# A change to a kernel

A Trainium2 kernel in raw Bass. Each change is traced through the code before it is run; then its result is given, and at the end why.

## The inputs

From the reference program:

~~~python
kernel_name = 'mk_seq_preln_d1_jaxref_r4_1eb070'
_drawn_inputs = setup_inputs
def setup_inputs(seed: int=0):
    np.random.seed(seed)
    _w = jnp.asarray
    def _L0_attn_setup():
        import jax, jax.numpy as jnp
        import numpy as np
        import math
        B, N, E, D = (4, 2048, 256, 64)
        key = jax.random.key(seed)
        kx, kq, kk, kv, ko = jax.random.split(key, 5)
        x = jax.random.normal(kx, (B, N, E), dtype=jnp.float32)
        wq = jnp.sign(jax.random.normal(kq, (D, E), dtype=jnp.float32)) / math.sqrt(E)
        wk = jnp.sign(jax.random.normal(kk, (D, E), dtype=jnp.float32)) / math.sqrt(E)
        wv = jnp.sign(jax.random.normal(kv, (D, E), dtype=jnp.float32)) / math.sqrt(E)
        wo = jnp.sign(jax.random.normal(ko, (E, D), dtype=jnp.float32)) / math.sqrt(D)
        return {'x': x, 'wq': wq, 'wk': wk, 'wv': wv, 'wo': wo}
    _L0_attn_in = _L0_attn_setup()
    def _L0_ffn_setup():
        import jax, jax.numpy as jnp
        import numpy as np
        from jax import lax
        H = 256
        E = 8
        E_MLP = E - 4
        TOP_K = 2
        I = 128
        KC = 4
        SHARED_SCALE = 1.0
        key = jax.random.key(seed)
        ks = jax.random.split(key, 8)
        B, S = (4, 1024)
        s_h = 1.0 / np.sqrt(H)
        s_i = 1.0 / np.sqrt(I)
        return {'hidden_states': jax.random.normal(ks[0], (B, S, H), dtype=jnp.float32), 'Wr': jax.random.normal(ks[1], (H, E), dtype=jnp.float32) * s_h, 'router_bias': jnp.zeros((E,), dtype=jnp.float32), 'Wg': jax.random.normal(ks[2], (E_MLP, H, I), dtype=jnp.float32) * s_h, 'Wu': jax.random.normal(ks[3], (E_MLP, H, I), dtype=jnp.float32) * s_h, 'Wd': jax.random.normal(ks[4], (E_MLP, I, H), dtype=jnp.float32) * s_i, 'conv_w': jax.random.normal(ks[5], (KC, 1, H), dtype=jnp.float32) * (1.0 / np.sqrt(KC)), 'conv_b': jnp.zeros((H,), dtype=jnp.float32)}
    _L0_ffn_in = _L0_ffn_setup()
    _d = {'L0_attn_x': _L0_attn_in['x'], 'L0_attn_wq': _L0_attn_in['wq'], 'L0_attn_wk': _L0_attn_in['wk'], 'L0_attn_wv': _L0_attn_in['wv'], 'L0_attn_wo': _L0_attn_in['wo'], 'L0_ffn_Wr': _L0_ffn_in['Wr'], 'L0_ffn_router_bias': _L0_ffn_in['router_bias'], 'L0_ffn_Wg': _L0_ffn_in['Wg'], 'L0_ffn_Wu': _L0_ffn_in['Wu'], 'L0_ffn_Wd': _L0_ffn_in['Wd'], 'L0_ffn_conv_w': _L0_ffn_in['conv_w'], 'L0_ffn_conv_b': _L0_ffn_in['conv_b']}
    _x0 = _d['L0_attn_x']
    _d['L0_attn_x'] = jax.random.normal(jax.random.fold_in(jax.random.key(seed), 1), (8, 2048, 256), dtype=_x0.dtype)
    del _x0
    return _d
def setup_inputs(seed=0):
    import zlib
    import numpy as np
    out = dict(_drawn_inputs(seed))
    spreads = {'L0_ffn_router_bias': (0.0, 0.8), 'L0_ffn_conv_b': (0.0, 0.8)}
    factors = {'L0_ffn_Wr': 8.0,
     'L0_ffn_Wg': 8.0,
     'L0_ffn_Wu': 8.0,
     'L0_ffn_Wd': 8.0,
     'L0_ffn_conv_w': 8.0}
    for name, (base, spread) in spreads.items():
        noise = np.random.default_rng([zlib.crc32(name.encode()), seed]).standard_normal(out[name].shape)
        drawn = base * np.exp(spread * noise) if base else spread * noise
        out[name] = jnp.asarray(drawn.astype(out[name].dtype))
    for name, factor in factors.items():
        out[name] = (out[name] * factor).astype(out[name].dtype)
    return out
~~~

## The kernel

This version passes the check below. Parts that the changes do not touch are left out, as marked.

~~~python
import math
from contextlib import ExitStack
import concourse.bass as bass
from concourse import mybir
F32 = mybir.dt.float32
F32R = mybir.dt.float32r
U32 = mybir.dt.uint32
ALU = mybir.AluOpType
ACT = mybir.ActivationFunctionType
AXX = mybir.AxisListType.X
P = 128
LAG = {"I": -1, "L": 0, "A": 1, "X": 4, "B": 5, "R": 6, "C": 7, "Y": 8}
UNROLL = 4
EPS_LN = 1e-5
EPS_W = 1e-9
class Step:
    def __init__(self, r, s, groups):
        self.r, self.s, self.groups = r, s, groups
    def on(self, stage):
        return 0 <= UNROLL * self.r + self.s - LAG[stage] < self.groups
    def was_on(self, stage):
        return 0 <= UNROLL * self.r + self.s - 1 - LAG[stage] < self.groups
    def later(self, stage, n):
        return UNROLL * self.r + self.s - LAG[stage] >= n
    def first(self, stage):
        return (self.s - LAG[stage]) % UNROLL == 0
    def last(self, stage):
        return (self.s - LAG[stage]) % UNROLL == UNROLL - 1
    def group(self, stage):
        return UNROLL * self.r + (self.s - LAG[stage])
    def slot(self, stage, n):
        return (self.s - LAG[stage]) % n
    def before(self, stage, per=1, extra=0):
        n = UNROLL * self.r + self.s - LAG[stage]
        return per * min(max(n, 0), self.groups) + extra
# ... lines 36 to 38 left out
    def chains(self, per=1, extra=0):
        k = (self.s - LAG["B"] - 1) // UNROLL + 1
        return per * min(max(self.r + k, 0), self.groups // UNROLL) + extra
    def chain(self):
        return self.first("B") and self.on("B")
GU_BANK = [k % 3 for k in range(8)]
def program(nc, x, wq, wkT, wvT, woT, wr, rbias, wg, wu, wd, convwb, cw_rows, out):
    T, H = x.shape
    D = wq.shape[0]
    NE = wr.shape[1]
    EM, _, I = wg.shape
    KC = convwb.shape[1] - 1
    HC = H // P
    TG = 4
    GT = TG * P
    NG = T // GT
    SCALE = math.sqrt(3.0 / D)
    assert D == 64 and I == P and HC == 2 and NG % UNROLL == 0
    ROUNDS = (NG + max(LAG.values())) // UNROLL
# ... lines 58 to 60 left out
    with ctx:
        def sb(name, shape, dt=F32):
            return ctx.enter_context(nc.sbuf_tensor(name, shape, dt))
        def bank(name):
            return ctx.enter_context(nc.psum_tensor(name, [P, 512], F32))
        def sem(name):
            return ctx.enter_context(nc.semaphore(name))
        wq_sb = sb("wq_sb", [D, H])
        wkT_sb = sb("wkT_sb", [P, HC, D])
        wvT_sb = sb("wvT_sb", [P, HC, D])
        woT_sb = sb("woT_sb", [D, H])
        wr_sb = sb("wr_sb", [P, HC, NE])
# ... lines 73 to 78 left out
        ident = sb("ident", [P, P])
# ... lines 80 to 89 left out
        rstd1 = sb("rstd1", [P, TG])
        shift1 = sb("shift1", [P, TG])
        xn = sb("xn", [P, 2, TG, H])
        xnT_hi = sb("xnT_hi", [P, 4, HC, GT], F32R)
        xnT_lo = sb("xnT_lo", [P, 4, HC, GT], F32R)
        gram = sb("gram", [P, 4, P])
        p1 = sb("p1", [P, HC, D])
        et = sb("et", [D, D])
        ff = sb("ff", [D, H])
        m_hi = sb("m_hi", [P, HC, H], F32R)
        m_lo = sb("m_lo", [P, HC, H], F32R)
        acc = sb("acc", [P, 4, TG, H])
        stats2 = sb("stats2", [P, TG, 6])
        mv2 = sb("mv2", [P, TG, 2])
# ... lines 104 to 107 left out
        PAD = KC - 1
# ... lines 109 to 139 left out
        ps_gram = bank("ps_gram")
        ps_gu = [bank(f"ps_gu{k}") for k in range(3)]
        ps_y = [bank(f"ps_y{h}") for h in range(2)]
        ps_sh = [bank(f"ps_sh{k}") for k in range(2)]
        w_loaded = sem("w_loaded")
        xa_loaded = [sem(f"xa_loaded{k}") for k in range(2)]
        acc_loaded = [sem(f"acc_loaded{k}") for k in range(4)]
        out_stored = [sem(f"out_stored{k}") for k in range(4)]
        cw_stored = sem("cw_stored")
# ... lines 149 to 164 left out
        gramT_done, gramT_out = sem("gramT_done"), sem("gramT_out")
        p1_done, p1_out = sem("p1_done"), sem("p1_out")
        et_done, et_out = sem("et_done"), sem("et_out")
        f_done, f_out = sem("f_done"), sem("f_out")
        m_done, mhi_out, mlo_out = sem("m_done"), sem("mhi_out"), sem("mlo_out")
        xnT_done = sem("xnT_done")
        xnThi_ready = sem("xnThi_ready")
        xnTlo_ready = sem("xnTlo_ready")
        attn_done = sem("attn_done")
# ... lines 174 to 195 left out
        hid_ready = sem("hid_ready")
# ... lines 197 to 205 left out
        y_done = sem("y_done")
        out_ready = sem("out_ready")
        CT = HC * PAD
        N_LOADS = 7 + 2 * EM + 1
        NSPLIT = 3
        def steps(body):
            for r in range(ROUNDS):
                for s in range(UNROLL):
                    body(Step(r, s, NG))
        block = ctx.enter_context(nc.Block())
        @block.sync
        def _(sp):
            def load_x(st):
                if st.later("I", 2):
                    sp.wait_ge(xn_ready, st.before("I", TG, -TG))
                sp.dma_start(xa[:, st.slot("I", 2)], x_rows[:, bass.ds(st.group("I") * TG, TG), :])\
                    .then_inc(xa_loaded[st.slot("I", 2)], 16)
            load_x(Step(0, -1, NG))
            load_x(Step(0, 0, NG))
            sp.dma_start(wq_sb[:, :], wq).then_inc(w_loaded, 16)
            sp.dma_start(wkT_sb[:, :, :], wkT.rearrange("(c p) d -> p c d", p=P)).then_inc(w_loaded, 16)
            sp.dma_start(wvT_sb[:, :, :], wvT.rearrange("(c p) d -> p c d", p=P)).then_inc(w_loaded, 16)
            sp.dma_start(woT_sb[:, :], woT).then_inc(w_loaded, 16)
            sp.dma_start(wr_sb[:, :, :], wr.rearrange("(c p) e -> p c e", p=P)).then_inc(w_loaded, 16)
            sp.dma_start(conv_w[:, :, :], convwb.rearrange("(c p) k -> p c k", p=P)).then_inc(w_loaded, 16)
            sp.dma_start(bias8[:, :], rbias.partition_broadcast(P)).then_inc(w_loaded, 16)
            for e in range(EM):
                sp.dma_start(wg_st[:, e], wg[e].rearrange("(c p) i -> p c i", p=P)).then_inc(w_loaded, 16)
                sp.dma_start(wu_st[:, e], wu[e].rearrange("(c p) i -> p c i", p=P)).then_inc(w_loaded, 16)
            sp.dma_start(wd_st, wd.rearrange("e i n -> i e n")).then_inc(w_loaded, 16)
            def body(st):
                if st.on("I") and st.group("I") >= 2:
                    load_x(st)
                if st.on("Y"):
                    k = st.slot("Y", 4)
                    for h in range(2):
                        sp.wait_ge(out_ready, st.before("Y", 2, h + 1))
                        sp.dma_start(out_rows[:, bass.ds(st.group("Y") * TG + 2 * h, 2), :],
                                     acc[:, k, 2 * h:2 * h + 2]).then_inc(out_stored[k], 16)
                if st.on("R"):
                    k = st.slot("R", 2)
                    rows = cw_rows[bass.ds(st.group("R"), 1)]
                    sp.wait_ge(cwT_ready, st.before("R", 1, 1))
                    sp.dma_start(rows.rearrange("a e (t n) -> (a e t) n", t=TG), cwT[:, :]).then_inc(cw_stored, 16)
                    sp.wait_ge(cw_stored, st.before("R", 16, 16))
                    if st.before("R") < 2:
                        sp.wait_ge(whi_ready, NSPLIT)
                        sp.wait_ge(wlo_ready, NSPLIT)
                    sp.dma_start(cwb[:, k].rearrange("p e n -> p (e n)"),
                                 rows.rearrange("a e n -> (a e n)").partition_broadcast(P))\
                        .then_inc(cwb_loaded[k], 16)
                if st.on("X"):
                    k = st.slot("X", 4)
                    if st.later("X", 4):
                        sp.wait_ge(out_stored[k], st.uses("X", 4, 32))
                    sp.dma_start(acc[:, k], x_rows[:, bass.ds(st.group("X") * TG, TG), :])\
                        .then_inc(acc_loaded[k], 16)
            steps(body)
            for k in range(4):
                sp.wait_ge(out_stored[k], 32 * (NG // 4))
            sp.wait_ge(cw_stored, 16 * NG)
        @block.tensor
        def _(pe):
            def three(dst, a_hi, a_lo, b_hi, b_lo, start, stop):
                nc.tensor.matmul(dst, a_hi, b_hi, start=start, stop=False, skip_group_check=True)
                nc.tensor.matmul(dst, a_hi, b_lo, start=False, stop=False, skip_group_check=True)
                return nc.tensor.matmul(dst, a_lo, b_hi, start=False, stop=stop, skip_group_check=True)
            def gate_up(st, k):
                e, w = divmod(k, 2)
                q = st.slot("C", 2)
                if k == 0:
                    pe.wait_ge(x2Tlo_ready, st.before("C", HC, HC))
                if k >= 3:
                    ke, kw = divmod(k - 3, 2)
                    pe.wait_ge((gate_ready, hid_ready)[kw], st.before("C", EM, ke + 1))
                else:
                    ke, kw = divmod((6, 7, 5)[k], 2)
                    if st.later("C", 1):
                        pe.wait_ge((gate_ready, hid_ready)[kw], st.before("C", EM, ke + 1 - EM))
                for c in range(HC):
                    last = three(ps_gu[GU_BANK[k]][:, :], wgu_hi[:, w, e, c], wgu_lo[:, w, e, c],
                                 x2T_hi[:, q, c], x2T_lo[:, q, c], c == 0, c == HC - 1)
                last.then_inc(gu_done, 1)
            def down(st, stage, e):
                pe.wait_ge(hidlo_ready[e % 2], st.before(stage, EM // 2, e // 2 + 1))
                q = e % 2
                for h in range(2):
                    for k in range(2):
                        tok = slice((2 * h + k) * P, (2 * h + k + 1) * P)
                        last = three(ps_y[h][:, k * H:(k + 1) * H], hid_hi[:, q, tok], hid_lo[:, q, tok],
                                     wd_hi[:, e], wd_lo[:, e], False, e == EM - 1)
                    if h == 0 and e == EM - 1:
                        last.then_inc(y_done, 1)
                last.then_inc(down_done, 1)
            def conv_transpose(st):
                pe.wait_ge(conv_ready, st.before("C", CT, CT))
                if st.later("C", 1):
                    pe.wait_ge(out_ready, st.before("C", 2))
                for h in range(2):
                    for k in range(2):
                        t = 2 * h + k
                        for c in range(HC):
                            at = k * H + c * P
                            last = nc.tensor.matmul(ps_y[h][:, at:at + P], conv[:, c, t * P:(t + 1) * P],
                                                    ident[:, :], is_transpose=True, start=(at == 0), stop=False,
                                                    skip_group_check=True)
                last.then_inc(conv_moved, 1)
            def gram_matrix(st):
                pe.wait_ge(xn_ready, st.before("A", TG, TG))
                if st.first("A") and st.chain():
                    pe.wait_ge(mlo_out, st.chains(1, 1))
                q = st.slot("A", 2)
                for t in range(TG):
                    start = st.first("A") and t == 0
                    stop = st.last("A") and t == TG - 1
                    nc.tensor.matmul(ps_gram[:, 0:H], xn[:, q, t, 0:P], xn[:, q, t, :], start=start, stop=stop,
                                     skip_group_check=True)
                    last = nc.tensor.matmul(ps_gram[:, H:H + P], xn[:, q, t, P:H], xn[:, q, t, P:H],
                                            start=False, stop=stop, skip_group_check=True)
                last.then_inc(gram_done, 1)
            def xn_transpose(st, c):
                pe.wait_ge(xn_ready, st.before("A", TG, TG))
                if c == 1 and st.on("R"):
                    pe.wait_ge(cwT_ready, st.before("R", 1, 1))
                elif st.on("B"):
                    pe.wait_ge(x1_ready, st.before("B", 2, 2 - c))
                elif st.later("A", 1):
                    pe.wait_ge(xnTlo_ready, st.before("A", HC, c - 1))
                for t in range(TG):
                    last = nc.tensor.transpose(ps_sh[c][:, t * P:(t + 1) * P],
                                               xn[:, st.slot("A", 2), t, c * P:(c + 1) * P], ident[:, :])
                last.then_inc(xnT_done, 1)
            def x2_transpose(st, c):
                if st.was_on("A"):
                    pe.wait_ge(xnTlo_ready, st.before("A", HC, c - 1))
                elif c == 0:
                    pe.wait_ge(x1_ready, st.before("B", 2))
                else:
                    pe.wait_ge(cwT_ready, st.before("R"))
                for t in range(TG):
                    if c == 0:
                        pe.wait_ge(x2_ready, st.before("R", TG, t + 1))
                    last = nc.tensor.transpose(ps_sh[c][:, t * P:(t + 1) * P],
                                               x2[:, st.slot("R", 2), t, c * P:(c + 1) * P], ident[:, :])
                last.then_inc(x2T_done, 1)
            def router(st):
                pe.wait_ge(x2T_ready, st.before("R", HC, HC))
                pe.wait_ge(x2Tlo_ready, st.before("R", HC, 1))
                b, q = ps_sh[0], st.slot("R", 2)
                for t in range(TG):
                    for c in range(HC):
                        last = nc.tensor.matmul(b[:, t * NE:(t + 1) * NE],
                                                x2T[:, q, c, PAD + t * P:PAD + (t + 1) * P], wr_sb[:, c],
                                                start=(c == 0), stop=(c == HC - 1))
                last.then_inc(router_done, 1)
            def attention(st, h):
                if h == 0 and st.chain():
                    pe.wait_ge(mlo_out, st.chains(1, 1))
                if h == 0 and st.on("R"):
                    pe.wait_ge(x2Tlo_ready, st.before("R", HC, HC))
                elif h == 0:
                    pe.wait_ge(xnTlo_ready, st.before("A", HC))
                elif st.on("R"):
                    pe.wait_ge(logits_ready, st.before("R", 1, 1))
                else:
                    pe.wait_ge(xnTlo_ready, st.before("A", HC, -1))
                if h == 0:
                    pe.wait_ge(xnTlo_ready, st.before("B", HC, HC))
                b, q = ps_sh[1 - h], st.slot("B", 4)
                for k in range(2):
                    tok = slice((2 * h + k) * P, (2 * h + k + 1) * P)
                    for c in range(HC):
                        last = three(b[:, k * H:(k + 1) * H], xnT_hi[:, q, c, tok], xnT_lo[:, q, c, tok],
                                     m_hi[:, c], m_lo[:, c], c == 0, c == HC - 1)
                last.then_inc(attn_done, 1)
            def weights_transpose(st):
                pe.wait_ge(cw_ready, st.before("R", 1, 1))
                if st.on("B"):
                    pe.wait_ge(x1_ready, st.before("B", 2, 1))
                else:
                    pe.wait_ge(x2Tlo_ready, st.before("R", HC, HC))
                nc.tensor.transpose(ps_sh[1][0:EM * TG, 0:P],
                                    cw[:, st.slot("R", 2), 0:EM].rearrange("p e t -> p (e t)"), ident[:, :])\
                    .then_inc(cwT_done, 1)
# ... lines 390 to 392 left out
            def chain_p1(st):
                pe.wait_ge(gramT_out, st.chains(1, 1))
                for m, blocks in enumerate((((0, 0), (3, 1)), ((1, 0), (2, 1)))):
                    for n, (b, c) in enumerate(blocks):
                        last = nc.tensor.matmul(ps_gram[:, m * D:(m + 1) * D], gram[:, b], wvT_sb[:, c],
                                                start=(n == 0), stop=(n == len(blocks) - 1))
                last.then_inc(p1_done, 1)
            def chain_et(st):
                pe.wait_ge(p1_out, st.chains(1, 1))
                for c in range(HC):
                    last = nc.tensor.matmul(ps_gram[0:D, 0:D], p1[:, c], wkT_sb[:, c], start=(c == 0),
                                            stop=(c == HC - 1))
                last.then_inc(et_done, 1)
            def chain_f(st):
                nc.tensor.matmul(ps_gram[0:D, 0:H], et[:, :], woT_sb[:, :], start=True, stop=True).then_inc(f_done, 1)
            def chain_m(st):
                pe.wait_ge(f_out, st.chains(1, 1))
                for c in range(HC):
                    last = nc.tensor.matmul(ps_gram[:, c * H:(c + 1) * H], wq_sb[:, c * P:(c + 1) * P], ff[:, :],
                                            start=True, stop=True)
                last.then_inc(m_done, 1)
            pe.wait_ge(ident_ready, 1)
            def body(st):
                c_on, y_on, r_on, a_on, b_on, m_on = (st.on("C"), st.on("Y"), st.on("R"), st.on("A"), st.on("B"),
                                                      st.chain())
                if b_on and st.before("B") == 0:
                    pe.wait_ge(w_loaded, 16 * N_LOADS)
                if c_on and st.before("C") == 0:
                    pe.wait_ge(wlo_ready, NSPLIT)
# ... lines 422 to 438 left out
                if r_on:
                    router(st)
                if m_on:
                    pe.wait_ge(et_out, st.chains(1, 1))
                if c_on:
                    gate_up(st, 3)
                if m_on:
                    chain_f(st)
                if c_on:
                    gate_up(st, 4)
                if m_on:
                    chain_m(st)
                if c_on:
                    conv_transpose(st)
                    down(st, "C", 0)
# ... lines 454 to 462 left out
                    gate_up(st, 6)
                    down(st, "C", 1)
                    gate_up(st, 7)
                if a_on and not r_on:
                    xn_transpose(st, 0)
                    xn_transpose(st, 1)
                if a_on:
# ... lines 470 to 480 left out
        def _(act):
            def copy(dst, src, scale=1.0):
                return nc.scalar.activation(dst, src, ACT.Copy, scale=scale)
            def silu(st, e):
                act.wait_ge(gu_done, st.before("C", 2 * EM, 2 * e + 1))
                if st.later("C", 1) or e > 1:
                    act.wait_ge(hid_ready, st.before("C", EM, e - 1))
                nc.scalar.activation(gate[:, e % 2], ps_gu[GU_BANK[2 * e]][:, :], ACT.Silu)\
                    .then_inc(gate_ready, 1)
            def hid_high(st, e):
                act.wait_ge(hid_ready, st.before("C", EM, e + 1))
                if st.later("C", 1) or e > 1:
                    act.wait_ge(down_done, st.before("C", EM, e - 1))
                copy(hid_hi[:, e % 2], hid[:, e % 2]).then_inc(hidhi_ready, 1)
            def x2T_out(st, c):
# ... lines 496 to 504 left out
                copy(x2T_hi[:, q, c], ps_sh[c][:, :]).then_inc(x2Thi_ready, 1)
            def chain_copy(st, done, count, pairs, out_sem, scale=1.0):
                act.wait_ge(done, count)
                for dst, src in pairs:
                    copy(dst, src, scale).then_inc(out_sem, 1)
            def split_weights():
                act.wait_ge(w_loaded, 16 * N_LOADS)
                copy(wgu_hi[:, 0].rearrange("p e c i -> p (e c i)"), wg_st.rearrange("p e c i -> p (e c i)"))\
                    .then_inc(whi_ready, 1)
                copy(wgu_hi[:, 1].rearrange("p e c i -> p (e c i)"), wu_st.rearrange("p e c i -> p (e c i)"))\
                    .then_inc(whi_ready, 1)
                copy(wd_hi[:, :, :], wd_st).then_inc(whi_ready, 1)
            def xnT_high(st, c):
                act.wait_ge(xnT_done, st.before("A", HC, c + 1))
                copy(xnT_hi[:, st.slot("A", 4), c], ps_sh[c][:, :]).then_inc(xnThi_ready, 1)
            def norm1(st):
                q = st.slot("L", 2)
                act.wait_ge(shift1_ready, st.before("L", 1, 1))
                if st.later("L", 2):
                    act.wait_ge(gram_done, st.before("L", 1, -1))
                    act.wait_ge(xnT_done, st.before("L", HC, -HC))
                for t in range(TG):
                    nc.scalar.activation(xn[:, q, t], xa[:, q, t], ACT.Identity, bias=shift1[:, t:t + 1],
                                         scale=rstd1[:, t:t + 1]).then_inc(xn_ready, 1)
            def norm2(st):
                q = st.slot("B", 2)
                act.wait_ge(shift2_ready, st.before("B", 1, 1))
                if st.later("B", 2):
                    act.wait_ge(relu_added, st.before("B", 1, -1))
                    act.wait_ge(x2T_done, st.before("B", HC, -HC))
                for t in range(TG):
                    nc.scalar.activation(x2[:, q, t], acc[:, st.slot("B", 4), t], ACT.Identity,
                                         bias=shift2[:, t:t + 1], scale=rstd2[:, t:t + 1]).then_inc(x2_ready, 1)
            def body(st):
# ... lines 539 to 556 left out
                if c_on:
                    silu(st, 1)
                if m_on:
                    chain_copy(st, et_done, st.chains(1, 1), [(et[:, :], ps_gram[0:D, 0:D])], et_out)
                if r_on:
                    act.wait_ge(router_done, st.before("R", 1, 1))
                    if st.later("R", 1):
                        act.wait_ge(enx_ready, st.before("R"))
                    copy(logits[:, :], ps_sh[0][:, 0:TG * NE]).then_inc(logits_ready, 1)
                if m_on:
                    chain_copy(st, f_done, st.chains(1, 1), [(ff[:, :], ps_gram[0:D, 0:H])], f_out, SCALE)
                if c_on:
                    hid_high(st, 0)
                if m_on:
                    chain_copy(st, m_done, st.chains(1, 1),
                               [(m_hi[:, :, :], ps_gram[:, :].rearrange("p (c n) -> p c n", c=HC))], mhi_out)
                if c_on:
                    silu(st, 2)
                    q = st.slot("C", 2)
                    for t in range(TG):
                        act.wait_ge(ident_added, st.before("C", TG, t + 1))
                        nc.scalar.activation(x2[:, q, t], x2[:, q, t], ACT.Relu, scale=cw[:, q, EM + 3, t:t + 1])\
                            .then_inc(relu_ready, 1)
                    hid_high(st, 1)
                if r_on:
                    q = st.slot("R", 2)
                    act.wait_ge(x2T_ready, st.before("R", HC, HC))
                    if st.later("R", 1):
                        act.wait_ge(conv_moved, st.before("R"))
# ... lines 586 to 594 left out
                if r_on:
                    act.wait_ge(cwT_done, st.before("R", 1, 1))
                    if st.later("R", 1):
                        act.wait_ge(cw_stored, st.before("R", 16))
                    copy(cwT[:, :], ps_sh[1][0:EM * TG, 0:P]).then_inc(cwT_ready, 1)
                if st.on("A") and r_on:
                    xnT_high(st, 0)
                if c_on:
                    hid_high(st, 3)
                if st.on("A") and r_on:
                    xnT_high(st, 1)
                if st.on("B"):
                    norm2(st)
            steps(body)
        @block.vector
        def _(dve):
            v = nc.vector
# ... lines 612 to 614 left out
            def hidden(st, e):
                dve.wait_ge(gatew_ready, st.before("C", EM, e + 1))
                dve.wait_ge(gu_done, st.before("C", 2 * EM, 2 * e + 2))
                if st.later("C", 1) or e > 1:
                    dve.wait_ge(hidlo_ready[e % 2], st.before("C", EM // 2, e // 2))
                v.tensor_tensor(hid[:, e % 2], ps_gu[GU_BANK[2 * e + 1]][:, :], gate[:, e % 2], ALU.mult)\
                    .then_inc(hid_ready, 1)
# ... lines 622 to 660 left out
            RT = 12 + 2 * TG
            def flat(t):
                return t.rearrange("p t e -> p (t e)")
            def route(st):
                q = st.slot("R", 2)
                issued = [0]
                def after():
                    dve.wait_ge(rt, st.before("R", RT, issued[0]))
                def done(ins):
                    issued[0] += 1
                    ins.then_inc(rt, 1)
                dve.wait_ge(enx_ready, st.before("R", 1, 1))
                done(v.tensor_scalar(den[:, :], enx[:, :], 1.0, None, ALU.add))
                after()
                done(v.reciprocal(flat(score[:, :, :]), den[:, :]))
                after()
                done(v.tensor_tensor(biased[:, :, :], score[:, :, :],
                                     bias8[:, :].unsqueeze(1).broadcast_to([P, TG, NE]), ALU.add))
                turn(rt, st.before("R", RT, issued[0]))
                for t in range(TG):
                    done(v.max(top8[:, t], biased[:, t]))
                turn(rt, st.before("R", RT, issued[0]))
                for t in range(TG):
                    done(v.max_index(idx8[:, t], top8[:, t], biased[:, t]))
                after()
                done(v.tensor_copy(idxf[:, :, :], idx8[:, :, 0:2]))
                after()
                for n in range(2):
                    done(v.tensor_tensor(hot[:, n], iota_f[:, :].unsqueeze(1).broadcast_to([P, TG, NE]),
                                         idxf[:, :, n:n + 1].broadcast_to([P, TG, NE]), ALU.is_equal))
                after()
                done(v.tensor_tensor(chosen[:, :, :], hot[:, 0], hot[:, 1], ALU.add))
                after()
                done(v.tensor_tensor(raw[:, :, :], chosen[:, :, :], score[:, :, :], ALU.mult))
                after()
                done(v.tensor_reduce(wsum[:, :], raw[:, :, :], AXX, ALU.add))
                after()
                done(v.tensor_scalar(wsum_eps[:, :], wsum[:, :], EPS_W, None, ALU.add))
                after()
                done(v.reciprocal(winv[:, :], wsum_eps[:, :]))
                after()
                if st.later("R", 2):
                    dve.wait_ge(relu_ready, st.before("R", TG, -TG))
                    dve.wait_ge(cwT_done, st.before("R", 1, -1))
                v.tensor_tensor(cw[:, q].rearrange("p e t -> p t e"), raw[:, :, :],
                                winv[:, :].unsqueeze(2).broadcast_to([P, TG, NE]), ALU.mult).then_inc(cw_ready, 1)
                dve.wait_ge(cw_ready, st.before("R", 1, 1))
                done(v.tensor_tensor(coef[:, q], cw[:, q, EM], cw[:, q, EM + 2], ALU.add))
                assert issued[0] == RT
            def x2T_low(st, c):
                q = st.slot("R", 2)
                dve.wait_ge(x2Thi_ready, st.before("R", HC, c + 1))
                v.tensor_tensor(x2T_lo[:, q, c], ps_sh[c][:, :], x2T_hi[:, q, c].bitcast(F32), ALU.subtract)\
                    .then_inc(x2Tlo_ready, 1)
            def split_weights():
                dve.wait_ge(w_loaded, 16 * N_LOADS)
                dve.wait_ge(whi_ready, NSPLIT)
                for hi, lo, full in ((wgu_hi[:, 0].rearrange("p e c i -> p (e c i)"),
                                      wgu_lo[:, 0].rearrange("p e c i -> p (e c i)"),
                                      wg_st.rearrange("p e c i -> p (e c i)")),
                                     (wgu_hi[:, 1].rearrange("p e c i -> p (e c i)"),
                                      wgu_lo[:, 1].rearrange("p e c i -> p (e c i)"),
                                      wu_st.rearrange("p e c i -> p (e c i)")),
                                     (wd_hi[:, :, :], wd_lo[:, :, :], wd_st)):
                    v.tensor_tensor(lo, full, hi.bitcast(F32), ALU.subtract).then_inc(wlo_ready, 1)
            def output(st, h):
                k = st.slot("Y", 4)
# ... lines 728 to 734 left out
            def body(st):
# ... lines 736 to 771 left out
                        v.scalar_tensor_tensor(a, x2[:, q, t], coef[:, q, t:t + 1], a, ALU.mult, ALU.add)\
                            .then_inc(ident_added, 1)
                if m_on:
                    dve.wait_ge(mhi_out, st.chains(1, 1))
                    v.tensor_tensor(m_lo[:, :, :], ps_gram[:, :].rearrange("p (c n) -> p c n", c=HC),
                                    m_hi[:, :, :].bitcast(F32), ALU.subtract).then_inc(mlo_out, 1)
                if c_on:
                    dve.wait_ge(relu_ready, st.before("C", TG, TG))
                    k = st.slot("C", 4)
                    v.tensor_tensor(acc[:, k], acc[:, k], x2[:, st.slot("C", 2)], ALU.add).then_inc(relu_added, 1)
# ... lines 782 to 791 left out
                    route(st)
                if c_on:
                    hidden(st, 3)
                if st.on("A"):
                    for c in range(HC):
                        q = st.slot("A", 4)
                        if not r_on:
                            dve.wait_ge(xnT_done, st.before("A", HC, c + 1))
                            v.tensor_copy(xnT_hi[:, q, c], ps_sh[c][:, :]).then_inc(xnThi_ready, 1)
                        dve.wait_ge(xnThi_ready, st.before("A", HC, c + 1))
                        v.tensor_tensor(xnT_lo[:, q, c], ps_sh[c][:, :], xnT_hi[:, q, c].bitcast(F32), ALU.subtract)\
                            .then_inc(xnTlo_ready, 1)
            dve.wait_ge(iota_ready, 1)
            v.tensor_copy(iota_f[:, :], iota_u[:, :]).then_inc(iotaf_ready, 1)
            dve.wait_ge(iotaf_ready, 1)
            steps(body)
        @block.gpsimd
        def _(pool):
            g = nc.gpsimd
            g.memset(ident[:, :], 0.0).then_inc(zeroed, 1)
            pool.wait_ge(zeroed, 1)
            g.affine_select(out=ident[:, :], in_=ident[:, :], compare_op=ALU.not_equal, fill=1.0, base=0,
                            pattern=[[-1, P]], channel_multiplier=1).then_inc(ident_ready, 1)
            g.iota(iota_u[:, :], pattern=[[1, NE]], base=0, channel_multiplier=0).then_inc(iota_ready, 1)
            g.memset(half_neg[:, :], -0.5).then_inc(const_ready, 1)
            g.memset(inv_e[:, :], math.exp(-1.0)).then_inc(const_ready, 1)
            g.memset(eps_ln[:, :], EPS_LN).then_inc(const_ready, 1)
            g.memset(zero4[:, :], 0.0).then_inc(const_ready, 1)
            pool.wait_ge(const_ready, 4)
            def norm_factors(mv, negm, rstd, shift, aggr, aggr_n, veps, veps_n, rstd_ready, rstd_n, ready):
                pool.wait_ge(aggr, aggr_n)
                g.tensor_tensor(mv[:, :, 1], mv[:, :, 1], eps_ln[:, :], ALU.add).then_inc(veps, 1)
                g.tensor_tensor(negm[:, :], zero4[:, :], mv[:, :, 0], ALU.subtract).then_inc(veps, 1)
                pool.wait_ge(veps, veps_n)
                g.tensor_tensor(rstd[:, :], mv[:, :, 1], half_neg[:, :], ALU.pow).then_inc(rstd_ready, 1)
                pool.wait_ge(rstd_ready, rstd_n)
                g.tensor_tensor(shift[:, :], negm[:, :], rstd[:, :], ALU.mult).then_inc(ready, 1)
            def norm1_factors(st):
                if st.on("L"):
                    if st.later("L", 1):
                        pool.wait_ge(xn_ready, st.before("L", TG))
                    norm_factors(mv1, negm1, rstd1, shift1, aggr1, st.before("L", TG, TG), veps1,
                                 st.before("L", 2, 2), rstd1_ready, st.before("L", 1, 1), shift1_ready)
            def gate_weight(st, e):
                q = st.slot("C", 2)
                if e == 0:
                    pool.wait_ge(cwb_loaded[q], st.uses("C", 2, 16, 16))
                pool.wait_ge(gate_ready, st.before("C", EM, e + 1))
                g.tensor_tensor(gate[:, e % 2], gate[:, e % 2], cwb[:, q, e], ALU.mult).then_inc(gatew_ready, 1)
            def hid_low(st, e):
                pool.wait_ge(hidhi_ready, st.before("C", EM, e + 1))
                g.tensor_tensor(hid_lo[:, 1], hid[:, 1], hid_hi[:, 1].bitcast(F32), ALU.subtract)\
                    .then_inc(hidlo_ready[1], 1)
            def body(st):
                c_on, r_on = st.on("C"), st.on("R")
                if not c_on:
                    norm1_factors(st)
                if c_on:
                    gate_weight(st, 0)
                    gate_weight(st, 1)
                if r_on:
                    pool.wait_ge(logits_ready, st.before("R", 1, 1))
                    g.tensor_tensor(enx[:, :], inv_e[:, :], logits[:, :], ALU.pow).then_inc(enx_ready, 1)
                if c_on:
                    gate_weight(st, 2)
                    hid_low(st, 1)
                    norm1_factors(st)
                    gate_weight(st, 3)
                if st.on("B"):
                    if st.later("B", 1):
                        pool.wait_ge(x2_ready, st.before("B", TG))
                    norm_factors(mv2, negm2, rstd2, shift2, aggr2, st.before("B", TG, TG), veps2,
                                 st.before("B", 2, 2), rstd2_ready, st.before("B", 1, 1), shift2_ready)
                if c_on:
                    hid_low(st, 3)
            steps(body)
def kernel(**inputs):
# ... lines 869 to 873 left out
    B, N, H = a["attn_x"].shape
    KC = a["ffn_conv_w"].shape[0]
    EM = a["ffn_Wg"].shape[0]
# ... lines 877 to 890 left out
    for name, v in laid_out.items():
        v = np.ascontiguousarray(v)
        arrays[f"in_{name}"] = v
        args.append(nc.dram_tensor(f"in_{name}", v.shape, mybir.dt.from_np(v.dtype), kind="ExternalInput").ap())
    group = 4 * P
    args.append(nc.dram_tensor("cw_rows", (B * N // group, EM, group), F32, kind="Internal").ap())
    args.append(nc.dram_tensor("out_0", (B * N, H), F32, kind="ExternalOutput").ap())
# ... lines 898 to 901 left out
~~~

## The check

Each version is built for the chip and then run in the instruction-level simulator with its race detector on. The run must end, and the outputs must be finite and agree with the reference within bounds. A version can fail by a data race, a semaphore race, a deadlock, NaN or inf, wrong values, a read of memory that it has not written, or a refusal by the build. The simulator fills memory that was never written with NaN and refuses most reads of bytes that still belong to an earlier tile.

## Change 1, to the kernel above

~~~diff
--- before.py
+++ after.py
@@ -9,7 +9,7 @@
 ACT = mybir.ActivationFunctionType
 AXX = mybir.AxisListType.X
 P = 128
-LAG = {"I": -1, "L": 0, "A": 1, "X": 4, "B": 5, "R": 6, "C": 7, "Y": 8}
+LAG = {"I": -1, "L": 0, "A": 1, "Q": 2, "X": 4, "B": 5, "R": 6, "C": 7, "Y": 8}
 UNROLL = 4
 EPS_LN = 1e-5
 EPS_W = 1e-9
@@ -66,6 +66,7 @@
         def sem(name):
             return ctx.enter_context(nc.semaphore(name))
         wq_sb = sb("wq_sb", [D, H])
+        wq2 = sb("wq2", [P, HC, 2 * D], F32R)
         wkT_sb = sb("wkT_sb", [P, HC, D])
         wvT_sb = sb("wvT_sb", [P, HC, D])
         woT_sb = sb("woT_sb", [D, H])
@@ -90,14 +91,15 @@
         rstd1 = sb("rstd1", [P, TG])
         shift1 = sb("shift1", [P, TG])
         xn = sb("xn", [P, 2, TG, H])
-        xnT_hi = sb("xnT_hi", [P, 4, HC, GT], F32R)
-        xnT_lo = sb("xnT_lo", [P, 4, HC, GT], F32R)
+        xnT_hi = sb("xnT_hi", [P, 2, HC, GT], F32R)
+        xnT_lo = sb("xnT_lo", [P, 2, HC, GT], F32R)
         gram = sb("gram", [P, 4, P])
         p1 = sb("p1", [P, HC, D])
-        et = sb("et", [D, D])
-        ff = sb("ff", [D, H])
-        m_hi = sb("m_hi", [P, HC, H], F32R)
-        m_lo = sb("m_lo", [P, HC, H], F32R)
+        et = sb("et", [D, 2, D])
+        f1 = sb("f1", [P, H], F32R)
+        f2 = sb("f2", [P, H], F32R)
+        q1 = sb("q1", [P, 4, GT], F32R)
+        q2 = sb("q2", [P, 4, GT], F32R)
         acc = sb("acc", [P, 4, TG, H])
         stats2 = sb("stats2", [P, TG, 6])
         mv2 = sb("mv2", [P, TG, 2])
@@ -142,6 +144,7 @@
         ps_y = [bank(f"ps_y{h}") for h in range(2)]
         ps_sh = [bank(f"ps_sh{k}") for k in range(2)]
         w_loaded = sem("w_loaded")
+        wq_loaded = sem("wq_loaded")
         xa_loaded = [sem(f"xa_loaded{k}") for k in range(2)]
         acc_loaded = [sem(f"acc_loaded{k}") for k in range(4)]
         out_stored = [sem(f"out_stored{k}") for k in range(4)]
@@ -165,8 +168,11 @@
         gramT_done, gramT_out = sem("gramT_done"), sem("gramT_out")
         p1_done, p1_out = sem("p1_done"), sem("p1_out")
         et_done, et_out = sem("et_done"), sem("et_out")
-        f_done, f_out = sem("f_done"), sem("f_out")
-        m_done, mhi_out, mlo_out = sem("m_done"), sem("mhi_out"), sem("mlo_out")
+        f_done, fhi_out, flo_out = sem("f_done"), sem("fhi_out"), sem("flo_out")
+        wqT_done, wqhi_out, wqlo_out = sem("wqT_done"), sem("wqhi_out"), sem("wqlo_out")
+        q_done = sem("q_done")
+        qhi_ready = sem("qhi_ready")
+        qlo_ready = sem("qlo_ready")
         xnT_done = sem("xnT_done")
         xnThi_ready = sem("xnThi_ready")
         xnTlo_ready = sem("xnTlo_ready")
@@ -206,7 +212,7 @@
         y_done = sem("y_done")
         out_ready = sem("out_ready")
         CT = HC * PAD
-        N_LOADS = 7 + 2 * EM + 1
+        N_LOADS = 6 + 2 * EM + 1
         NSPLIT = 3
         def steps(body):
             for r in range(ROUNDS):
@@ -222,7 +228,7 @@
                     .then_inc(xa_loaded[st.slot("I", 2)], 16)
             load_x(Step(0, -1, NG))
             load_x(Step(0, 0, NG))
-            sp.dma_start(wq_sb[:, :], wq).then_inc(w_loaded, 16)
+            sp.dma_start(wq_sb[:, :], wq).then_inc(wq_loaded, 16)
             sp.dma_start(wkT_sb[:, :, :], wkT.rearrange("(c p) d -> p c d", p=P)).then_inc(w_loaded, 16)
             sp.dma_start(wvT_sb[:, :, :], wvT.rearrange("(c p) d -> p c d", p=P)).then_inc(w_loaded, 16)
             sp.dma_start(woT_sb[:, :], woT).then_inc(w_loaded, 16)
@@ -280,7 +286,9 @@
                     pe.wait_ge((gate_ready, hid_ready)[kw], st.before("C", EM, ke + 1))
                 else:
                     ke, kw = divmod((6, 7, 5)[k], 2)
-                    if st.later("C", 1):
+                    if k == 2 and st.was_on("Q"):
+                        pe.wait_ge(qlo_ready, st.before("Q"))
+                    elif st.later("C", 1):
                         pe.wait_ge((gate_ready, hid_ready)[kw], st.before("C", EM, ke + 1 - EM))
                 for c in range(HC):
                     last = three(ps_gu[GU_BANK[k]][:, :], wgu_hi[:, w, e, c], wgu_lo[:, w, e, c],
@@ -313,7 +321,7 @@
             def gram_matrix(st):
                 pe.wait_ge(xn_ready, st.before("A", TG, TG))
                 if st.first("A") and st.chain():
-                    pe.wait_ge(mlo_out, st.chains(1, 1))
+                    pe.wait_ge(flo_out, st.chains(1, 1))
                 q = st.slot("A", 2)
                 for t in range(TG):
                     start = st.first("A") and t == 0
@@ -331,6 +339,8 @@
                     pe.wait_ge(x1_ready, st.before("B", 2, 2 - c))
                 elif st.later("A", 1):
                     pe.wait_ge(xnTlo_ready, st.before("A", HC, c - 1))
+                elif c == 1:
+                    pe.wait_ge(wqlo_out, 1)
                 for t in range(TG):
                     last = nc.tensor.transpose(ps_sh[c][:, t * P:(t + 1) * P],
                                                xn[:, st.slot("A", 2), t, c * P:(c + 1) * P], ident[:, :])
@@ -358,9 +368,30 @@
                                                 x2T[:, q, c, PAD + t * P:PAD + (t + 1) * P], wr_sb[:, c],
                                                 start=(c == 0), stop=(c == HC - 1))
                 last.then_inc(router_done, 1)
+            def wq_transpose():
+                pe.wait_ge(wq_loaded, 16)
+                for c in range(HC):
+                    last = nc.tensor.transpose(ps_sh[1][:, c * D:(c + 1) * D], wq_sb[:, c * P:(c + 1) * P],
+                                               ident[0:D, 0:D])
+                last.then_inc(wqT_done, 1)
+            def q_project(st):
+                if st.before("Q") == 0:
+                    pe.wait_ge(wqlo_out, 1)
+                pe.wait_ge(xnTlo_ready, st.before("Q", HC, HC))
+                if st.on("C"):
+                    pe.wait_ge(hid_ready, st.before("C", EM, 3))
+                else:
+                    pe.wait_ge(qlo_ready, st.before("Q"))
+                q = st.slot("Q", 2)
+                for c in range(HC):
+                    nc.tensor.matmul(ps_gu[2][:, :], wq2[:, c], xnT_hi[:, q, c], start=(c == 0), stop=False,
+                                     skip_group_check=True)
+                    last = nc.tensor.matmul(ps_gu[2][:, :], wq2[:, c], xnT_lo[:, q, c], start=False,
+                                            stop=(c == HC - 1), skip_group_check=True)
+                last.then_inc(q_done, 1)
             def attention(st, h):
                 if h == 0 and st.chain():
-                    pe.wait_ge(mlo_out, st.chains(1, 1))
+                    pe.wait_ge(flo_out, st.chains(1, 1))
                 if h == 0 and st.on("R"):
                     pe.wait_ge(x2Tlo_ready, st.before("R", HC, HC))
                 elif h == 0:
@@ -370,13 +401,15 @@
                 else:
                     pe.wait_ge(xnTlo_ready, st.before("A", HC, -1))
                 if h == 0:
-                    pe.wait_ge(xnTlo_ready, st.before("B", HC, HC))
+                    pe.wait_ge(qhi_ready, st.before("B", 2, 2))
+                    pe.wait_ge(qlo_ready, st.before("B", 1, 1))
                 b, q = ps_sh[1 - h], st.slot("B", 4)
                 for k in range(2):
                     tok = slice((2 * h + k) * P, (2 * h + k + 1) * P)
-                    for c in range(HC):
-                        last = three(b[:, k * H:(k + 1) * H], xnT_hi[:, q, c, tok], xnT_lo[:, q, c, tok],
-                                     m_hi[:, c], m_lo[:, c], c == 0, c == HC - 1)
+                    at = slice(k * H, (k + 1) * H)
+                    nc.tensor.matmul(b[:, at], q1[:, q, tok], f1[:, :], start=True, stop=False, skip_group_check=True)
+                    last = nc.tensor.matmul(b[:, at], q2[:, q, tok], f2[:, :], start=False, stop=True,
+                                            skip_group_check=True)
                 last.then_inc(attn_done, 1)
             def weights_transpose(st):
                 pe.wait_ge(cw_ready, st.before("R", 1, 1))
@@ -404,14 +437,10 @@
                                             stop=(c == HC - 1))
                 last.then_inc(et_done, 1)
             def chain_f(st):
-                nc.tensor.matmul(ps_gram[0:D, 0:H], et[:, :], woT_sb[:, :], start=True, stop=True).then_inc(f_done, 1)
-            def chain_m(st):
-                pe.wait_ge(f_out, st.chains(1, 1))
-                for c in range(HC):
-                    last = nc.tensor.matmul(ps_gram[:, c * H:(c + 1) * H], wq_sb[:, c * P:(c + 1) * P], ff[:, :],
-                                            start=True, stop=True)
-                last.then_inc(m_done, 1)
+                nc.tensor.matmul(ps_gram[:, 0:H], et[:, :, :].rearrange("v a k -> v (a k)"), woT_sb[:, :],
+                                 start=True, stop=True).then_inc(f_done, 1)
             pe.wait_ge(ident_ready, 1)
+            wq_transpose()
             def body(st):
                 c_on, y_on, r_on, a_on, b_on, m_on = (st.on("C"), st.on("Y"), st.on("R"), st.on("A"), st.on("B"),
                                                       st.chain())
@@ -439,15 +468,13 @@
                 if r_on:
                     router(st)
                 if m_on:
-                    pe.wait_ge(et_out, st.chains(1, 1))
+                    pe.wait_ge(et_out, st.chains(2, 2))
                 if c_on:
                     gate_up(st, 3)
                 if m_on:
                     chain_f(st)
                 if c_on:
                     gate_up(st, 4)
-                if m_on:
-                    chain_m(st)
                 if c_on:
                     conv_transpose(st)
                     down(st, "C", 0)
@@ -463,6 +490,8 @@
                     gate_up(st, 6)
                     down(st, "C", 1)
                     gate_up(st, 7)
+                if st.on("Q"):
+                    q_project(st)
                 if a_on and not r_on:
                     xn_transpose(st, 0)
                     xn_transpose(st, 1)
@@ -514,9 +543,20 @@
                 copy(wgu_hi[:, 1].rearrange("p e c i -> p (e c i)"), wu_st.rearrange("p e c i -> p (e c i)"))\
                     .then_inc(whi_ready, 1)
                 copy(wd_hi[:, :, :], wd_st).then_inc(whi_ready, 1)
+            def wq_high():
+                act.wait_ge(wqT_done, 1)
+                copy(wq2[:, :, 0:D], ps_sh[1][:, 0:HC * D].rearrange("p (c d) -> p c d", c=HC)).then_inc(wqhi_out, 1)
+            def q_high(st):
+                act.wait_ge(q_done, st.before("Q", 1, 1))
+                k = st.slot("Q", 4)
+                if st.later("Q", 4):
+                    act.wait_ge(attn_done, st.before("Q", 2, -6))
+                copy(q1[:, k], ps_gu[2][:, :]).then_inc(qhi_ready, 1)
+                act.wait_ge(qhi_ready, st.before("Q", 2, 1))
+                copy(q2[D:P, k], q1[0:D, k].bitcast(F32)).then_inc(qhi_ready, 1)
             def xnT_high(st, c):
                 act.wait_ge(xnT_done, st.before("A", HC, c + 1))
-                copy(xnT_hi[:, st.slot("A", 4), c], ps_sh[c][:, :]).then_inc(xnThi_ready, 1)
+                copy(xnT_hi[:, st.slot("A", 2), c], ps_sh[c][:, :]).then_inc(xnThi_ready, 1)
             def norm1(st):
                 q = st.slot("L", 2)
                 act.wait_ge(shift1_ready, st.before("L", 1, 1))
@@ -557,19 +597,18 @@
                 if c_on:
                     silu(st, 1)
                 if m_on:
-                    chain_copy(st, et_done, st.chains(1, 1), [(et[:, :], ps_gram[0:D, 0:D])], et_out)
+                    chain_copy(st, et_done, st.chains(1, 1), [(et[:, 0], ps_gram[0:D, 0:D]), (et[:, 1], ps_gram[0:D, 0:D])],
+                               et_out, SCALE)
                 if r_on:
                     act.wait_ge(router_done, st.before("R", 1, 1))
                     if st.later("R", 1):
                         act.wait_ge(enx_ready, st.before("R"))
                     copy(logits[:, :], ps_sh[0][:, 0:TG * NE]).then_inc(logits_ready, 1)
                 if m_on:
-                    chain_copy(st, f_done, st.chains(1, 1), [(ff[:, :], ps_gram[0:D, 0:H])], f_out, SCALE)
+                    chain_copy(st, f_done, st.chains(1, 1),
+                               [(f1[:, :], ps_gram[:, 0:H]), (f2[0:D, :], ps_gram[0:D, 0:H])], fhi_out)
                 if c_on:
                     hid_high(st, 0)
-                if m_on:
-                    chain_copy(st, m_done, st.chains(1, 1),
-                               [(m_hi[:, :, :], ps_gram[:, :].rearrange("p (c n) -> p c n", c=HC))], mhi_out)
                 if c_on:
                     silu(st, 2)
                     q = st.slot("C", 2)
@@ -597,6 +636,8 @@
                     if st.later("R", 1):
                         act.wait_ge(cw_stored, st.before("R", 16))
                     copy(cwT[:, :], ps_sh[1][0:EM * TG, 0:P]).then_inc(cwT_ready, 1)
+                if st.on("Q"):
+                    q_high(st)
                 if st.on("A") and r_on:
                     xnT_high(st, 0)
                 if c_on:
@@ -605,6 +646,7 @@
                     xnT_high(st, 1)
                 if st.on("B"):
                     norm2(st)
+            wq_high()
             steps(body)
         @block.vector
         def _(dve):
@@ -712,6 +754,17 @@
                 dve.wait_ge(x2Thi_ready, st.before("R", HC, c + 1))
                 v.tensor_tensor(x2T_lo[:, q, c], ps_sh[c][:, :], x2T_hi[:, q, c].bitcast(F32), ALU.subtract)\
                     .then_inc(x2Tlo_ready, 1)
+            def wq_low():
+                dve.wait_ge(wqhi_out, 1)
+                v.tensor_tensor(wq2[:, :, D:2 * D], ps_sh[1][:, 0:HC * D].rearrange("p (c d) -> p c d", c=HC),
+                                wq2[:, :, 0:D].bitcast(F32), ALU.subtract).then_inc(wqlo_out, 1)
+            def q_low(st):
+                k = st.slot("Q", 4)
+                dve.wait_ge(qhi_ready, st.before("Q", 2, 1))
+                if st.later("Q", 4):
+                    dve.wait_ge(attn_done, st.before("Q", 2, -6))
+                v.tensor_tensor(q2[0:D, k], ps_gu[2][0:D, :], q1[0:D, k].bitcast(F32), ALU.subtract)\
+                    .then_inc(qlo_ready, 1)
             def split_weights():
                 dve.wait_ge(w_loaded, 16 * N_LOADS)
                 dve.wait_ge(whi_ready, NSPLIT)
@@ -772,9 +825,9 @@
                         v.scalar_tensor_tensor(a, x2[:, q, t], coef[:, q, t:t + 1], a, ALU.mult, ALU.add)\
                             .then_inc(ident_added, 1)
                 if m_on:
-                    dve.wait_ge(mhi_out, st.chains(1, 1))
-                    v.tensor_tensor(m_lo[:, :, :], ps_gram[:, :].rearrange("p (c n) -> p c n", c=HC),
-                                    m_hi[:, :, :].bitcast(F32), ALU.subtract).then_inc(mlo_out, 1)
+                    dve.wait_ge(fhi_out, st.chains(2, 2))
+                    v.tensor_tensor(f2[D:P, :], ps_gram[D:P, 0:H], f1[D:P, :].bitcast(F32), ALU.subtract)\
+                        .then_inc(flo_out, 1)
                 if c_on:
                     dve.wait_ge(relu_ready, st.before("C", TG, TG))
                     k = st.slot("C", 4)
@@ -792,9 +845,11 @@
                     route(st)
                 if c_on:
                     hidden(st, 3)
+                if st.on("Q"):
+                    q_low(st)
                 if st.on("A"):
                     for c in range(HC):
-                        q = st.slot("A", 4)
+                        q = st.slot("A", 2)
                         if not r_on:
                             dve.wait_ge(xnT_done, st.before("A", HC, c + 1))
                             v.tensor_copy(xnT_hi[:, q, c], ps_sh[c][:, :]).then_inc(xnThi_ready, 1)
@@ -804,6 +859,7 @@
             dve.wait_ge(iota_ready, 1)
             v.tensor_copy(iota_f[:, :], iota_u[:, :]).then_inc(iotaf_ready, 1)
             dve.wait_ge(iotaf_ready, 1)
+            wq_low()
             steps(body)
         @block.gpsimd
         def _(pool):
~~~

### Trace

1. Hunks in order.
 - `LAG` gains `"Q": 2`; max stays 8.
 - New `wq2` [P, 2, 128] F32R.
 - `xnT_hi`/`xnT_lo` go from 4 slots to 2; `et` is doubled; `ff`, `m_hi`, `m_lo` become `f1`, `f2`; `q1`, `q2` have 4 slots each.
 - Semaphores: `wq_loaded`, the `wqT`/`wqhi`/`wqlo` trio, `fhi_out`, `flo_out`, `q_done`, `qhi_ready`, `qlo_ready` in; `f_out`, `m_done`, `mhi_out`, `mlo_out` out.
 - `N_LOADS` drops by one, and the wq DMA moves to `wq_loaded`.
 - PE: `gate_up` k=2 wait, `gram_matrix` wait, first `xn_transpose` c=1 wait, `wq_transpose` (`ps_sh[1]`), `q_project` (`ps_gu[2]`), `attention` operands and waits, wider `chain_f`, `chain_m` gone.
 - ACT: `wq_high`, `q_high`, `xnT_high` slot, chain copies.
 - DVE: `wq_low`, `q_low`, `f2` low half, `xnT` slot.

2. Loads. On `w_loaded` remain wkT, wvT, woT, wr, conv, bias = 6, then 2·EM and wd: `6 + 2 * EM + 1` matches. The only reader of `wq_sb` is now `wq_transpose`, behind `pe.wait_ge(wq_loaded, 16)` and `ident_ready`. The two x loads ahead of it do not wait (n = 0 and 1). No startup stall.

3. Startup chain. Each transpose takes [64,128] with a [64,64] identity to [128,64], in `ps_sh[1]` columns 0:64 and 64:128. ACT copies after `wqT_done`; DVE subtracts after `wqhi_out`; so ACT and DVE never read that bank together. Who writes `ps_sh[1]` next? `xn_transpose(st, 1)` at step 1: R off, B off, `later("A", 1)` false, so it takes `pe.wait_ge(wqlo_out, 1)`. Both halves of `wq2` are written before `q_project`'s own `wqlo_out` wait at its first group. Closed.

4. Algebra. `wq2[:, c]` is stationary, 128 columns: PSUM rows 0:64 are wq_hi·x (qa), rows 64:128 are wq_lo·x (qb). `q1` = [qa_hi; qb]. `q2[D:P]` = qa_hi, `q2[0:D]` = qa − qa_hi. `chain_f` with `et` repeated gives F in rows 0:64 and again in 64:128. `f1` = [F_hi; F_hi], `f2` = [F_hi; F_lo]. The sum is qa_hi·F_hi + qb·F_hi + qa_lo·F_hi + qa_hi·F_lo, the same three-term product plus the weight's low part. Formerly M = wqᵀ·ff and the output was xnᵀ·M = (wq·xn)ᵀ·ff, the same function. SCALE leaves the `ff` copy and enters both `et` copies, once in the product. wq is ±1/16, so qb is about zero. Values agree.

5. Two `xnT` slots. Group g is written at step g+1 in slot g%2 and read at g+2 by `q_project`, slot (s−2)%2 = g%2. Group g+2 overwrites it at step g+3. Example g=4: read at step 6, overwritten at 7. The ACT or DVE write waits on `xnT_done` of group 6, whose transposes are issued on PE at step 7, after `q_project` at step 6. The Trainium skill (TensorE) says matmuls start and complete in program order, so the read is over. The DVE low write follows `xnThi_ready`. Attention no longer reads `xnT`, so its long lifetime is gone.

6. Four `q` slots. Group g is written at step g+2 and read by attention at g+5; group g+4 writes at g+6. For Q group 4 at step 6, `attn_done` ≥ 2·4−6 = 2: both halves of group 0, issued at step 5. For group 31 the wait is 56, which is groups 0–27. ACT and DVE both carry it. DVE's old read of `q1` precedes `qlo_ready`, which attention waited on, so its overwrite is ordered too.

7. `qhi_ready` counts. Group n: the first copy brings 2n+1, the second 2n+2. The second copy waits `before("Q", 2, 1)` = 2n+1, which guards the same-engine read of `q1`. `q_low` waits 2n+1. Attention waits `before("B", 2, 2)` = 2n+2 and `qlo_ready` n+1. All increments of `qhi_ready` come from ACT, whose queue is strict FIFO. Every byte of `q1`, `q2` is covered.

8. Bank `ps_gu[2]`. `GU_BANK` gives it to k=2 and k=5. `q_project` comes after `gate_up(st, 7)`. With C on, it waits `hid_ready` ≥ 4n+3, the read of k=5 by `hidden(2)`; with C off, `qlo_ready` ≥ Q's earlier count. Step 7: `gate_up` k=2 has `was_on("Q")` true and waits `qlo_ready` ≥ `before("Q")` = 5, groups 0–4. Does that lose the old k=5 wait? At step 8 PE already waited on it in step 7's `q_project`. Q's last step is 33; step 34 waits 32 through `was_on`; step 35 takes the old branch. ACT reads the bank first and DVE only after that copy, and `qlo_ready` implies both ended. No collision.

9. Chain counts. Each `chain_copy` increments per pair, so `et_out` and `fhi_out` rise by 2; waits are `chains(2, 2)`. `chain_f` overwrites `ps_gram` after both `et` reads. ACT reads F, DVE then reads rows 64:128 after `fhi_out`, so the engines are apart. The next writer, `gram_matrix` at a first A with chain on, waits `flo_out`. The old `f1`/`f2` readers on PE are the earlier steps' attention, earlier on PE than `chain_f`; `f_done` covers them. `attention` waits `flo_out` before the new ones are read.

10. Do the removed attention waits leave `ps_sh[1]` bare? Its bank waits are separate: `x2Tlo_ready` with R on, `xnTlo_ready` ≥ `before("A", HC)` otherwise. Both remain.

11. Can the engines block? ACT's `q_high` stands before `xnT_high` and `hid_high(3)`. It needs `q_project`, which needs `hidden(2)` and PE work through `down(st, "C", 1)` and `gate_up` 7; those need silu 2 and hid_high 1, printed earlier on ACT. `hid_high(3)` feeds `down` 3, not shown ahead of `q_project`. `q_low` follows `hidden(3)`, whose inputs do not come from Q. The positions of `attention`, `hidden(2)`, residual and silu 3 are in omitted `body` lines; nothing printed makes a cycle.

12. Legality and space. All the new F32R operands are written as F32R by ACT or DVE. The copy from partitions 0:64 to 64:128 starts on quadrant boundaries; the Trainium skill states no rule against it for ScalarE. DVE inputs at `D:P` all start at 64. `q_project` writes 512 fp32 columns, one bank. Per partition: −16384 −4096 +16384 +256 +1024 +1024 = −1792 bytes. Five more semaphores are small growth.

13. Forecast. No printed line yields a fault. The riskiest new access is `q_project` borrowing `ps_gu[2]`, closed by `hid_ready` ≥ 4n+3 before it and `pe.wait_ge(qlo_ready, st.before("Q"))` after it. What stays open is the omitted `body` order around the new ACT stall.

Verdict before the run: it passes the check (chance of passing: 88 in 100).

### Result

The version passed the check. It also gave the right result on a Trainium2 chip.

## Why change 1 passed

A near version failed with a data race:

~~~text
PsumBankConflict: PSUM bank conflict (core 0): PE WRITE(ps_gu2) and the earlier DVE READ(ps_gu2) both use PSUM bank 3, partitions 0-31, and nothing orders them: the earlier instruction is DVE instruction #1965 and engine PE is only synchronized with DVE instructions through #1964.
Prior Instruction I-12576 : DVE TensorTensor wait:S[attn_done]>=56 out=[dt.float32r@q2_set+1536:[[2048, 64], [1, 512]]] in=[dt.float32@ps_gu2_set:[[512, 64], [1, 512]], dt.float32@q1_set+1536:[[2048, 64], [1, 512]]] op=AluOpType.subtract  update:S[qlo_ready]++1
[cut]
~~~

From that version to this one:

~~~diff
--- before.py
+++ after.py
@@ -287,5 +287,5 @@
                 else:
                     ke, kw = divmod((6, 7, 5)[k], 2)
-                    if k == 2 and (st.on("A") or st.on("Q")):
+                    if k == 2 and st.was_on("Q"):
                         pe.wait_ge(qlo_ready, st.before("Q"))
                     elif st.later("C", 1):
~~~

The weak spot is `ps_gu[2]`, now shared by gate/up products 2 and 5 and by `q_project`. NG is 32, so Q runs in steps 2 to 33 and C in steps 7 to 38. From step 6 on, the next writer after `q_project` is the following step's `gate_up` k=2. It must wait for `q_low`, the last reader of the bank. The line that ensures this is `if k == 2 and st.was_on("Q"):` with `pe.wait_ge(qlo_ready, st.before("Q"))`. `was_on("Q")` covers steps 3 to 34, and at step 34 the wait is for 32.

The near version tested `st.on("A") or st.on("Q")`. A ends at step 32 and Q at 33, so both are false at step 34. PE then took the old branch, `hid_ready` ≥ 4·27 − 1 = 107, which says nothing about `q_low` of group 31. The message fits: `wait:S[attn_done]>=56` is 2·31 − 6, and `q1_set+1536` is slot 3 = 31 mod 4. The printed message names the PE side only as a write of `ps_gu2`, so that it is step 34's k=2 product is likely, from the count.

The rule comes from the message and the Trainium skill (PSUM): two engines on one bank and quadrant must be ordered.

The trace in hindsight. The forecast was right. Step 8 decided it: "step 34 waits 32 through was_on" is the exact trip at which the near version raced, and its recount holds (27 C groups before it, 32 Q groups). The −1792 bytes, the five extra semaphores, and the waits of 2, 56, 2n+1 and 4n+3 also recount correctly. Step 11 rested partly on left-out `body` lines. The pass settles its open doubt about a stall. Both the simulator and the chip ran the partition-shifting ScalarE copy that step 12 left without a stated rule, and gave the right result.

To carry over. When a new stage borrows a PSUM bank in a software pipeline, check that the next step's writer takes its wait on whether the borrower ran in the previous step, and count the first step after the borrower's last trip by hand.
